# MoE second layer: the last two hidden chunks run block by block, with per-block hand-over of the outputs to bias, weighting and row adds

A Trainium2 kernel in raw Bass, reviewed for correctness before it was run.

## The reference

~~~python
import numpy as np
import jax
import jax.numpy as jnp
def _softmax(x, axis=-1):
    return jax.nn.softmax(x, axis=axis)
def _gelu(x):
    return jax.nn.gelu(x, approximate=True)
def _silu(x):
    return jax.nn.silu(x)
def _sigmoid(x):
    return jax.nn.sigmoid(x)
def _layernorm(x, axis=-1, eps=1e-05):
    m = jnp.mean(x, axis=axis, keepdims=True)
    v = jnp.var(x, axis=axis, keepdims=True)
    return (x - m) / jnp.sqrt(v + eps)
def _scatter_add(tgt, idx, src, axis=0):
    return tgt.at[idx].add(src)
def _segment_sum(src, seg, n):
    return jax.ops.segment_sum(src, seg, n)
kernel_name = 'mk_seq_preln_d1_jaxref_r4_629980'
def setup_inputs(seed: int=0):
    np.random.seed(seed)
    _w = jnp.asarray
    def _L0_attn_setup():
        import jax, jax.numpy as jnp
        import numpy as np
        HID = 512
        HEADS = 16
        HD = HID // HEADS
        EPS = 1e-06
        def _heads(x, b, s):
            return x.reshape(b, s, HEADS, HD).transpose(0, 2, 1, 3)
        key = jax.random.key(seed)
        ks = jax.random.split(key, 9)
        s = 1.0 / np.sqrt(HID)
        return {'hidden_states': jax.random.normal(ks[0], (4, 1024, HID), jnp.float32), 'q_w': jax.random.normal(ks[1], (HID, HID), jnp.float32) * s, 'q_b': jnp.zeros((HID,), jnp.float32), 'k_w': jax.random.normal(ks[2], (HID, HID), jnp.float32) * s, 'k_b': jnp.zeros((HID,), jnp.float32), 'v_w': jax.random.normal(ks[3], (HID, HID), jnp.float32) * s, 'v_b': jnp.zeros((HID,), jnp.float32), 'o_w': jax.random.normal(ks[4], (HID, HID), jnp.float32) * s, 'o_b': jnp.zeros((HID,), jnp.float32)}
    _L0_attn_in = _L0_attn_setup()
    def _L0_ffn_setup():
        import math
        import jax, jax.numpy as jnp
        import numpy as np
        NUM_EXPERTS = 8
        TOP_K = 2
        CAP_FACTOR = 1.25
        D_MODEL = 512
        D_HIDDEN = 2048
        B, S = (4, 512)
        key = jax.random.key(seed)
        ks = jax.random.split(key, 6)
        x = jax.random.normal(ks[0], (B, S, D_MODEL), dtype=jnp.float32)
        gating_w = jax.random.normal(ks[1], (D_MODEL, NUM_EXPERTS), dtype=jnp.float32) * (1.0 / math.sqrt(D_MODEL))
        w1 = jax.random.normal(ks[2], (NUM_EXPERTS, D_MODEL, D_HIDDEN), dtype=jnp.float32) * (1.0 / math.sqrt(D_MODEL))
        b1 = jnp.zeros((NUM_EXPERTS, D_HIDDEN), dtype=jnp.float32)
        w2 = jax.random.normal(ks[3], (NUM_EXPERTS, D_HIDDEN, D_MODEL), dtype=jnp.float32) * (1.0 / math.sqrt(D_HIDDEN))
        b2 = jnp.zeros((NUM_EXPERTS, D_MODEL), dtype=jnp.float32)
        return {'x': x, 'gating_w': gating_w, 'w1': w1, 'b1': b1, 'w2': w2, 'b2': b2}
    _L0_ffn_in = _L0_ffn_setup()
    _d = {'L0_attn_hidden_states': _L0_attn_in['hidden_states'], 'L0_attn_q_w': _L0_attn_in['q_w'], 'L0_attn_q_b': _L0_attn_in['q_b'], 'L0_attn_k_w': _L0_attn_in['k_w'], 'L0_attn_k_b': _L0_attn_in['k_b'], 'L0_attn_v_w': _L0_attn_in['v_w'], 'L0_attn_v_b': _L0_attn_in['v_b'], 'L0_attn_o_w': _L0_attn_in['o_w'], 'L0_attn_o_b': _L0_attn_in['o_b'], 'L0_ffn_gating_w': _L0_ffn_in['gating_w'], 'L0_ffn_w1': _L0_ffn_in['w1'], 'L0_ffn_b1': _L0_ffn_in['b1'], 'L0_ffn_w2': _L0_ffn_in['w2'], 'L0_ffn_b2': _L0_ffn_in['b2']}
    _x0 = _d['L0_attn_hidden_states']
    _d['L0_attn_hidden_states'] = jax.random.normal(jax.random.fold_in(jax.random.key(seed), 1), (4, 1024, 512), dtype=_x0.dtype)
    del _x0
    return _d
def reference(L0_attn_hidden_states, L0_attn_q_w, L0_attn_q_b, L0_attn_k_w, L0_attn_k_b, L0_attn_v_w, L0_attn_v_b, L0_attn_o_w, L0_attn_o_b, L0_ffn_gating_w, L0_ffn_w1, L0_ffn_b1, L0_ffn_w2, L0_ffn_b2):
    def _L0_attn_ref(hidden_states, q_w, q_b, k_w, k_b, v_w, v_b, o_w, o_b):
        import jax, jax.numpy as jnp
        import numpy as np
        HID = 512
        HEADS = 16
        HD = HID // HEADS
        EPS = 1e-06
        def _heads(x, b, s):
            return x.reshape(b, s, HEADS, HD).transpose(0, 2, 1, 3)
        b, s, _ = hidden_states.shape
        q = _heads(hidden_states @ q_w.T + q_b, b, s)
        k = _heads(hidden_states @ k_w.T + k_b, b, s)
        v = _heads(hidden_states @ v_w.T + v_b, b, s)
        qp = jax.nn.elu(q) + 1.0
        kp = jax.nn.elu(k) + 1.0
        kv = jnp.einsum('bhsd,bhse->bhde', kp, v)
        z = jnp.einsum('bhsd,bhd->bhs', qp, kp.sum(axis=2))[..., None]
        attn = jnp.einsum('bhsd,bhde->bhse', qp, kv) / (z + EPS)
        out = attn.transpose(0, 2, 1, 3).reshape(b, s, HID)
        return out @ o_w.T + o_b
    def _L0_ffn_ref(x, gating_w, w1, b1, w2, b2):
        import math
        import jax, jax.numpy as jnp
        import numpy as np
        NUM_EXPERTS = 8
        TOP_K = 2
        CAP_FACTOR = 1.25
        D_MODEL = 512
        D_HIDDEN = 2048
        B, S = (4, 512)
        b, s, d = x.shape
        x_flat = x.reshape(-1, d)
        T = x_flat.shape[0]
        num_items = T * TOP_K
        capacity = int(math.ceil(num_items / NUM_EXPERTS * CAP_FACTOR))
        gates = jax.nn.softmax(x_flat @ gating_w, axis=-1)
        topk_w, topk_idx = jax.lax.top_k(gates, TOP_K)
        norm_w = topk_w / (jnp.sum(topk_w, axis=-1, keepdims=True) + 1e-08)
        flat_e = topk_idx.reshape(-1)
        flat_t = jnp.repeat(jnp.arange(T, dtype=jnp.int32), TOP_K)
        flat_w = norm_w.reshape(-1)
        onehot = (flat_e[:, None] == jnp.arange(NUM_EXPERTS)[None, :]).astype(jnp.int32)
        pos_all = jnp.cumsum(onehot, axis=0) - 1
        position = jnp.take_along_axis(pos_all, flat_e[:, None].astype(jnp.int32), axis=1)[:, 0]
        valid = position < capacity
        pos_scatter = jnp.where(valid, position, capacity)
        buf = jnp.zeros((NUM_EXPERTS, capacity, d), dtype=x.dtype)
        buf = buf.at[flat_e, pos_scatter].set(x_flat[flat_t], mode='drop')
        h = jnp.maximum(jnp.einsum('ecd,edh->ech', buf, w1) + b1[:, None, :], 0.0)
        out_e = jnp.einsum('ech,ehd->ecd', h, w2) + b2[:, None, :]
        pos_gather = jnp.minimum(position, capacity - 1)
        gathered = out_e[flat_e, pos_gather]
        w_eff = jnp.where(valid, flat_w, 0.0)
        out_flat = jnp.zeros_like(x_flat).at[flat_t].add(gathered * w_eff[:, None])
        return out_flat.reshape(b, s, d)
    x = L0_attn_hidden_states
    x = x + _L0_attn_ref(_layernorm(x, axis=-1), L0_attn_q_w, L0_attn_q_b, L0_attn_k_w, L0_attn_k_b, L0_attn_v_w, L0_attn_v_b, L0_attn_o_w, L0_attn_o_b)
    x = x + _L0_ffn_ref(_layernorm(x, axis=-1), L0_ffn_gating_w, L0_ffn_w1, L0_ffn_b1, L0_ffn_w2, L0_ffn_b2)
    return x
_drawn_inputs = setup_inputs
def setup_inputs(seed=0):
    import zlib
    import numpy as np
    out = dict(_drawn_inputs(seed))
    spreads = {'L0_attn_q_b': (0.0, 0.685),
     'L0_attn_k_b': (0.0, 0.8),
     'L0_attn_v_b': (0.0, 0.1),
     'L0_attn_o_b': (0.0, 0.1),
     'L0_ffn_b1': (0.0, 0.1),
     'L0_ffn_b2': (0.0, 0.1)}
    factors = {'L0_attn_q_w': 3.376}
    for name, (base, spread) in spreads.items():
        noise = np.random.default_rng([zlib.crc32(name.encode()), seed]).standard_normal(out[name].shape)
        drawn = base * np.exp(spread * noise) if base else spread * noise
        out[name] = jnp.asarray(drawn.astype(out[name].dtype))
    for name, factor in factors.items():
        out[name] = (out[name] * factor).astype(out[name].dtype)
    return out
~~~

## The kernel before

This version passed the check below.

Parts that the change does not touch are left out, as marked.

~~~python
from contextlib import ExitStack
import concourse.bass as bass
from concourse import mybir
F32 = mybir.dt.float32
F32R = mybir.dt.float32r
I32 = mybir.dt.int32
ALU = mybir.AluOpType
ACT = mybir.ActivationFunctionType
AX = mybir.AxisListType
P = 128
HEAD_DIM = 32
LN_EPS = 1e-5
Z_EPS = 1e-6
W_EPS = 1e-8
CAPACITY_NUM, CAPACITY_DEN = 5, 4
TOP_K = 2
PAD = 1024
PAD_SLOTS = 512
def moe_block(nc, x_in, wq_t, bq, wk_t, bk, wv_t, bv, wo_t, bo, gate_w, w1, b1, w2, b2, out):
    B, S, D = x_in.shape
    E, _, HID = w1.shape
    T = B * S
    NT = S // P
    KC = D // P
    G = KC
    HPG = P // HEAD_DIM
    CAP = T * TOP_K * CAPACITY_NUM // (E * CAPACITY_DEN)
    STRIDE = CAP + P
    SLOTS = E * STRIDE
    BT = 4
    TT = BT * P
    MC = HID // P
    PAIRS = MC // 2
    HB = S // 512
    R = NT * E
    ROUTE_STEPS = 36 + NT
    TPE = 3
    XRING = 4
    RRING = 3
    QSLOTS = 3
# ... lines 41 to 43 left out
    normed = nc.dram_tensor("normed", [T + PAD, D], F32).ap()
    normed_t = normed[0:T, :].rearrange("(b t p) d -> b t p d", b=B, p=P)
    table = nc.dram_tensor("slot_table", [SLOTS + PAD_SLOTS, 2], F32).ap()
    ctx = ExitStack()
    with ctx:
        def sb(name, shape, dt=F32, scope=ctx):
            return scope.enter_context(nc.sbuf_tensor(name, shape, dt))
        def sem(name):
            return ctx.enter_context(nc.semaphore(name))
        bank = [ctx.enter_context(nc.psum_tensor(f"bank{i}", [P, 512], F32)) for i in range(8)]
# ... lines 54 to 57 left out
        FOURS, EXTRA, BEFORE, PACKED, COUNT = range(5)
# ... lines 59 to 61 left out
        grid_i = sb("grid_i", [P, 2, E, TPE], I32)
        b1_all = sb("b1_all", [P, E, MC])
        b1_cur = sb("b1_cur", [P, MC])
        b2_cur = sb("b2_cur", [P, D])
        tab_g = sb("tab_g", [P, BT, 2])
        tab_s = sb("tab_s", [P, BT, 2])
        pa = ExitStack()
        sa = lambda name, shape, dt=F32: sb(name, shape, dt, pa)
        whi, wlo = {}, {}
        for c in "kv":
# ... lines 72 to 174 left out
        NTILES = B * NT
        W = P + HPG
        Z0 = 3 * R
        QC = HB * KC
        N_ATT = B * QC
        MATRICES = "vkqo"
        MATRIX_STEPS = (2, 2, 5, 8)
        STATS, NORM, TURN_X, VK, KV, QUERY = 0, 1, 2, 3, 4, 6
        RESIDUAL, NUM, TURN_A, OUT, TURN_N, LOGIT = 13, 13, 14, 15, 16, 16
        KVD = NT + KV
        ROUTE = NT + LOGIT
        STEPS = NTILES + LOGIT
        LAST_KEYS = NTILES + VK - OUT
        COUNTS, SCATTER = 3, 5
        EARLY_BATCHES = 2
        EARLY_TABLE = (EARLY_BATCHES - 1) * NT + ROUTE + SCATTER + 4
        EARLY_TURN = {EARLY_TABLE + 3: (0, 1), EARLY_TABLE + 4: (2, 3)}
        EARLY_W1 = {EARLY_TABLE - 1: 0, EARLY_TABLE + 5: 1}
        EARLY_W1_AT = {2 * j - 4: j for j in range(2, PAIRS)}
        EARLY_W2_AT = {2 * j - 1: j for j in range(1, PAIRS)}
        def tile_at(t, lag):
            v = t - lag
            return v if 0 <= v < NTILES else None
        def batch_at(t, lag):
            b, rest = divmod(t - lag, NT)
            return b if rest == 0 and 0 <= b < B else None
        def logit_bank(b):
            return bank[5] if b < B - 1 else bank[3]
        def out_bank(v):
            return bank[7] if v < LAST_KEYS else bank[2] if v < NTILES - NT else bank[4]
        def q_slot(half):
            return (half + 1) % QSLOTS
        carrier = n_("carrier")
        planned, plan_ready = n_("planned"), n_("plan_ready")
        def carry(eng):
            eng.sem_inc(carrier, 1)
        def tiles_of(eng, e):
            n = eng.value_load(plan[0:1, slice(e, e + 1) if isinstance(e, int) else bass.ds(e, 1)],
                               min_val=0, max_val=64 * (TPE * E + 1) + 63)
            return (n >> 4) & 3, (n >> 2) & 3, n & 3, n >> 6
        def matrix_half(m, half):
            return stage[:, m % 2, 1024 * half:1024 * (half + 1)].rearrange("p (c d) -> p c d", c=KC // 2)
        def alloc_b():
            names = {}
# ... lines 219 to 226 left out
            b("et_hi", [P, KC, TT], F32R)
            b("et_lo", [P, KC, TT], F32R)
            b("xg", [P, BT, D])
            b("h32", [P, 2, TT])
            b("h_hi", [P, 4, TT], F32R)
            b("h_lo", [P, 4, TT], F32R)
            raw("w2_raw", [P, MC, D])
            b("w2_lo", [P, MC, D], F32R)
            b("w2_hi", [P, MC, D], F32R)
            b("ys", [P, BT, D])
            return names
        pa.close()
        nb = alloc_b()
        w1_hi, w1_lo, w2_hi, w2_lo = (nb[k] for k in ("w1_hi", "w1_lo", "w2_hi", "w2_lo"))
        w1_raw, w2_raw = nb["w1_raw"], nb["w2_raw"]
        xg, et_hi, et_lo, h32, h_hi, h_lo = (nb[k] for k in ("xg", "et_hi", "et_lo", "h32", "h_hi", "h_lo"))
        ys = nb["ys"]
        w1_landed = [n_(f"w1_landed{j}") for j in range(PAIRS)]
        w2_landed = [n_(f"w2_landed{j}") for j in range(PAIRS)]
        w1_split_hi, w1_ready = n_("w1_split_hi"), n_("w1_ready")
        w2_split_hi, w2_ready = n_("w2_split_hi"), n_("w2_ready")
        b1_landed, b1_copied = n_("b1_landed"), n_("b1_copied")
        b2_landed = n_("b2_landed")
        tabg_landed, tabs_copied = n_("tabg_landed"), n_("tabs_copied")
        gathered = [n_(f"gathered{i}") for i in range(BT)]
        added = [n_(f"added{i}") for i in range(BT)]
        adds_done = n_("adds_done")
        et_full, et_split_hi, et_ready = n_("et_full"), n_("et_split_hi"), n_("et_ready")
        h_full, h32_done, h_split_hi, h_ready = n_("h_full"), n_("h32_done"), n_("h_split_hi"), n_("h_ready")
        mm2_done = n_("mm2_done")
        y_read, y_done = n_("y_read"), n_("y_done")
        ctx.enter_context(pb)
        h_bank = bank[1:3]
        et_bank = bank[3:5]
        y_bank = [bank[i] for i in (0, 5, 6, 7)]
        LAG = 2
        TURN = 11
        EARLY_NEXT = 13
        W1_AT = {2 * j + 4: j for j in range(6)}
        W2_AT = {2 * j + 7: j for j in range(5)}
        block = ctx.enter_context(nc.Block())
        @block.sync
        def _(sp):
            def load_x(v):
                if v >= XRING:
                    sp.wait_ge(xn_done, v - XRING + 1)
                sp.dma_start(xb[:, v % XRING, :], xrows[v // NT, v % NT]).then_inc(x_landed[v % XRING], 16)
            def load_residual(v):
                if v >= RRING:
                    sp.wait_ge(x1_done, v - RRING + 1)
                sp.dma_start(xr[:, v % RRING, :], xrows[v // NT, v % NT]).then_inc(r_landed[v % RRING], 16)
            def load_matrix(m, w):
                if m >= 2:
                    sp.wait_ge(st_lo, 2 * (m - 1))
                for half in range(2):
                    sp.dma_start(matrix_half(m, half), w[256 * half:256 * (half + 1), :].rearrange("(c p) d -> p c d", p=P)) \
                        .then_inc(st_landed[2 * (m % 2) + half], 16)
            def store_rows(v):
                sp.wait_ge(x1_done, v + 1)
# ... lines 286 to 322 left out
            for t in range(1, STEPS):
# ... lines 324 to 333 left out
                if t == NTILES + KV:
                    sp.wait_ge(k_full, NTILES)
                    for j in range(PAIRS):
                        load_w1(0, j)
                    load_b2(0)
# ... lines 339 to 347 left out
            sp.wait_ge(o_full, NTILES)
            for j in range(5, PAIRS):
                load_w2(0, j)
            sp.wait_ge(plan_ready, 1)
            with sp.Fori(0, E - 1) as e:
                _, _, extra, before = tiles_of(sp, e)
                g = before + extra
                for s in range(1, MC + LAG, 2):
                    if s < MC:
                        sp.wait_ge(h_full, MC * g + s + 1)
                        carry(sp)
                        load_w1(e + 1, s // 2)
                    if s > LAG:
                        sp.wait_ge(mm2_done, MC * g + s - LAG + 1 + 4)
                        carry(sp)
                        load_w2(e + 1, s // 2 - 1)
                sp.wait_ge(y_read, BT * (g + 1) + 1)
                carry(sp)
                load_b2(e + 1)
        @block.gpsimd
        def _(pool):
# ... lines 369 to 392 left out
                pool.wait_ge(done, v + 1)
                nc.gpsimd.tensor_scalar(tmp_, var, LN_EPS, None, ALU.add).then_inc(step_done, 1)
                pool.wait_ge(step_done, v + 1)
                nc.gpsimd.tensor_tensor(out_, tmp_, nhalf[:], ALU.pow).then_inc(ready, 1)
            def load_table(e, t):
                at_ = (slice(e, e + 1) if isinstance(e, int) else bass.ds(e, 1),
                       slice(t, t + 1) if isinstance(t, int) else bass.ds(t, 1))
                first = pool.value_load(rows[0:1, at_[0], at_[1], 0], min_val=0, max_val=SLOTS + PAD_SLOTS - 3 * P)
                last = pool.value_load(rows[0:1, at_[0], at_[1], 1], min_val=0, max_val=SLOTS + PAD_SLOTS - P)
                carry(pool)
                nc.gpsimd.dma_start(tab_g[:, 0:3, :], table[bass.ds(first, 3 * P), :].rearrange("(h p) c -> p h c", p=P)) \
                    .then_inc(tabg_landed, 16)
                nc.gpsimd.dma_start(tab_g[:, 3, :], table[bass.ds(last, P), :]).then_inc(tabg_landed, 16)
            def gather(g):
                pool.wait_ge(tabg_landed, 32 * (g + 1))
                pool.wait_ge(et_full, KC * g + 1)
                carry(pool)
                for h in range(BT):
                    nc.gpsimd.indirect_dma_start(
                        out=xg[:, h, :], out_offset=None, in_=normed,
                        in_offset=bass.IndirectOffsetOnAxis(ap=tab_g[:, h, 0:1].bitcast(I32), axis=0),
                    ).then_inc(gathered[h], 16)
            def keep_table(g):
                for h in range(BT):
                    pool.wait_ge(gathered[h], 16 * (g + 1))
                carry(pool)
                nc.gpsimd.tensor_copy(tab_s[:], tab_g[:]).then_inc(tabs_copied, 1)
                pool.wait_ge(tabs_copied, g + 1)
            def add_rows(g):
                pool.wait_ge(y_done, BT * (g + 1))
                carry(pool)
                for h in range(BT):
                    nc.gpsimd.indirect_dma_start(
                        out=out, out_offset=bass.IndirectOffsetOnAxis(ap=tab_s[:, h, 0:1].bitcast(I32), axis=0),
                        in_=ys[:, h, :], in_offset=None, compute_op=ALU.add,
                    ).then_inc(added[h], 16)
                for h in range(BT):
                    pool.wait_ge(added[h], 16 * (g + 1))
                pool.sem_inc(adds_done, 1)
            pool.sem_inc(adds_done, 1)
            def scatter(b, c, first):
                pool.wait_ge(rec_done, TOP_K * b + c + 1)
                for i in range(first, first + NT // 2):
                    nc.gpsimd.indirect_dma_start(
                        out=table, out_offset=bass.IndirectOffsetOnAxis(ap=slot_i[:, c, i:i + 1], axis=0),
                        in_=rec[:, c, i, :], in_offset=None, bounds_check=SLOTS - 1, oob_is_err=False,
                    ).then_inc(scattered[(NT * c + i) % 4], 16)
            def scatter_landed(b):
                for q in range(4):
                    pool.wait_ge(scattered[q], 16 * (TOP_K * NT // 4) * (b + 1))
                pool.sem_inc(recs_free, 1)
            for t in range(STEPS):
                v = tile_at(t, RESIDUAL)
                if v is not None:
                    if v == 0:
                        pool.wait_ge(small_landed, 80)
                    pool.wait_ge(r_landed[v % RRING], 16 * (v // RRING + 1))
                    nc.gpsimd.tensor_tensor(xr[:, v % RRING, :], xr[:, v % RRING, :], bob[:], ALU.add) \
                        .then_inc(bo_added, 1)
                v = tile_at(t, OUT)
                if v is not None:
                    norm_scale(v, mv2_done, mv2[:, 1:2], ve2[:], rstd2[:], ve2_done, rstd2_done)
# ... lines 455 to 469 left out
                if t == EARLY_TABLE + 1:
# ... lines 471 to 475 left out
                    pool.wait_ge(tabg_landed, 32)
                    for h in range(BT):
                        nc.gpsimd.indirect_dma_start(
                            out=xg[:, h, :], out_offset=None, in_=normed[0:EARLY_BATCHES * S, :],
# ... lines 480 to 486 left out
            for c in range(TOP_K):
                for first in (0, NT // 2):
                    scatter(B - 1, c, first)
            scatter_landed(B - 1)
            for i in range(2):
# ... lines 492 to 514 left out
        def _(act):
# ... lines 516 to 527 left out
            def w2_split(e, j):
                act.wait_ge(w2_landed[j], 16 * e + 16)
                nc.scalar.activation(w2_hi[:, 2 * j:2 * j + 2, :], w2_raw[:, 2 * j:2 * j + 2, :], ACT.Copy) \
                    .then_inc(w2_split_hi, 1)
            def rows_hi(g, k):
# ... lines 533 to 535 left out
            def y_weight(g, h):
                act.wait_ge(tabs_copied, g + 1)
                act.wait_ge(y_read, BT * g + h + 2)
                nc.scalar.activation(ys[:, h, :], ys[:, h, :], ACT.Copy, scale=tab_s[:, h, 1:2]).then_inc(y_done, 1)
            def b1_load(e, before):
                src = b1_all[:, e, :] if isinstance(e, int) else b1_all[:, bass.ds(e, 1), :].rearrange("p a c -> p (a c)")
                act.wait_ge(h32_done, MC * before + 2)
                carry(act)
                nc.scalar.activation(b1_cur[:], src, ACT.Copy).then_inc(b1_copied, 1)
                act.wait_ge(b1_copied, e + 1)
                carry(act)
            def relu(g, mm):
                act.wait_ge(h_full, MC * g + mm + 1)
                act.wait_ge(h_ready, MC * g + mm + 1)
                nc.scalar.activation(h32[:, mm % 2, :], h_bank[mm % 2][:], ACT.Relu, bias=b1_cur[:, mm:mm + 1]) \
                    .then_inc(h32_done, 1)
            def tile(e, g, final, last):
                split = final and not last
                for mm in range(4, MC):
                    relu(g, mm)
                    if split and mm in W1_AT:
                        w1_split(e + 1, W1_AT[mm])
                    if split and mm in W2_AT:
                        w2_split(e + 1, W2_AT[mm])
                tile_end(e, g, split, last)
            def tile_end(e, g, split, last):
                act.wait_ge(h_full, MC * (g + 1))
                rows_hi(g + 1, 0)
                rows_hi(g + 1, 1)
                rows_hi(g + 1, 2)
                rows_hi(g + 1, 3)
                if split:
                    b1_load(e + 1, g + 1)
                    w1_split(e + 1, 6)
                    w2_split(e + 1, 5)
                for h in range(BT):
                    y_weight(g, h)
                if last:
                    return
                relu(g + 1, 0)
                if split:
# ... lines 577 to 659 left out
            early_weights(1)
            for mm in range(2, MC):
                relu(0, mm)
                early_weights(mm)
            act.wait_ge(plan_ready, 1)
            tile_end(0, 0, False, False)
            def expert(e, last):
                _, _, extra, before = tiles_of(act, e)
                with act.Fori(0, TPE - 1) as t:
                    with act.If(t < extra):
                        tile(e, before + t, False, False)
                tile(e, before + extra, True, last)
            with act.Fori(0, E - 1) as e:
                expert(e, False)
            expert(E - 1, True)
        @block.vector
        def _(dve):
            ve_ = nc.vector
            dve.sem_inc(h_ready, 2)
            dve.sem_inc(y_read, 1)
            dve.sem_inc(et_ready, 1)
# ... lines 681 to 699 left out
            dve.wait_ge(const_done, 3)
            def matrix_lo(m):
                for half in range(2):
                    two = slice(2 * half, 2 * half + 2)
                    dve.wait_ge(st_hi, 2 * m + half + 1)
                    ve_.tensor_tensor(wlo[MATRICES[m]][:, two, :], matrix_half(m, half),
                                      whi[MATRICES[m]][:, two, :].bitcast(F32), ALU.subtract).then_inc(st_lo, 1)
            def split_lo(src, dst, hi, done):
                ve_.tensor_tensor(dst, src[:].rearrange("p (c t) -> p c t", c=KC), hi.bitcast(F32),
                                  ALU.subtract).then_inc(done, 1)
            def w1_lo_part(e, j):
                dve.wait_ge(w1_split_hi, PAIRS * e + j + 1)
                cols = slice(256 * j, 256 * (j + 1))
                ve_.tensor_tensor(w1_lo[:, :, cols], w1_raw[:, :, cols], w1_hi[:, :, cols].bitcast(F32),
                                  ALU.subtract).then_inc(w1_ready, 1)
            def w2_lo_part(e, j):
                dve.wait_ge(w2_split_hi, PAIRS * e + j + 1)
                two = slice(2 * j, 2 * j + 2)
                ve_.tensor_tensor(w2_lo[:, two, :], w2_raw[:, two, :], w2_hi[:, two, :].bitcast(F32),
                                  ALU.subtract).then_inc(w2_ready, 1)
            def rows_lo(g, k):
                dve.wait_ge(et_split_hi, KC * g + k + 1)
                src = h_bank[k % 2] if isinstance(g, int) and g == 0 else et_bank[k % 2]
                ve_.tensor_tensor(et_lo[:, k, :], src[:], et_hi[:, k, :].bitcast(F32), ALU.subtract) \
                    .then_inc(et_ready, 1)
            def y_bias(e, g):
                dve.wait_ge(b2_landed, 16 * (e + 1))
                dve.wait_ge(adds_done, g + 1)
                for h in range(BT):
                    dve.wait_ge(mm2_done, MC * (g + 1) + 4)
                    ve_.tensor_tensor(ys[:, h, :], y_bank[h][:], b2_cur[:], ALU.add).then_inc(y_read, 1)
            def hidden(g, mm):
                v = MC * g + mm
                dve.wait_ge(h32_done, v + 3)
                dve.wait_ge(mm2_done, v + 1)
                ve_.tensor_copy(h_hi[:, mm % 4, :], h32[:, mm % 2, :]).then_inc(h_split_hi, 1)
                dve.wait_ge(h_split_hi, v + 1)
                ve_.tensor_tensor(h_lo[:, mm % 4, :], h32[:, mm % 2, :], h_hi[:, mm % 4, :].bitcast(F32),
                                  ALU.subtract).then_inc(h_ready, 1)
            def tile(e, g, final, last):
                split = final and not last
                for mm in range(4, MC):
                    hidden(g, mm)
                    if split and mm in W1_AT:
                        w1_lo_part(e + 1, W1_AT[mm])
                    if split and mm in W2_AT:
                        w2_lo_part(e + 1, W2_AT[mm])
                tile_end(e, g, split, last)
            def tile_end(e, g, split, last):
                rows_lo(g + 1, 0)
                rows_lo(g + 1, 1)
                rows_lo(g + 1, 2)
                rows_lo(g + 1, 3)
                if split:
                    w1_lo_part(e + 1, 6)
                    w2_lo_part(e + 1, 5)
                y_bias(e, g)
                if last:
                    return
                hidden(g + 1, 0)
                if split:
# ... lines 761 to 839 left out
            def attention(v):
                dve.wait_ge(num_full, v + 1)
                sides = ((bank[6][:, 0:(G - 1) * W], slice(0, G - 1)), (bank[5][:, Z0:Z0 + W], slice(G - 1, G)))
                for src, gs in sides:
                    ve_.tensor_scalar(zi[:, 0, gs, :], src.rearrange("p (g c) -> p g c", c=W)[:, :, P:W], Z_EPS,
# ... lines 845 to 852 left out
                for src, gs in sides:
                    ng = gs.stop - gs.start
                    ins = ve_.tensor_tensor(
                        at[:, v % 2, P * gs.start:P * gs.stop].rearrange("p (g h c) -> p g h c", h=HPG, c=HEAD_DIM),
                        src.rearrange("p (g c) -> p g c", c=W)[:, :, 0:P].rearrange("p g (h c) -> p g h c", h=HPG),
                        zi[:, 1, gs, :].unsqueeze(3).to_broadcast([P, ng, HPG, HEAD_DIM]), ALU.mult)
                ins.then_inc(at_done, 1)
            PARTS = (1, 6, 8, NT + 4, 9, 8)
            def stepper(b, part):
                k = [ROUTE_STEPS * b + sum(PARTS[:part]), 0]
                def step(ins):
                    k[1] += 1
                    ins.then_inc(route, 1)
                    dve.wait_ge(route, k[0] + k[1])
                return step, k
            def col(c):
                return m[:, c, :]
            def wide(ap):
                return ap.unsqueeze(2).to_broadcast([P, NT, E])
            efw = ef[:].unsqueeze(1).to_broadcast([P, NT, E])
            def read_logits(b):
# ... lines 874 to 943 left out
            for t in range(STEPS):
                v = tile_at(t, TURN_X)
                if v is not None:
                    cols = slice(P * (v % NT), P * (v % NT + 1))
                    dve.wait_ge(xt_hi_done, v + 1)
                    split_lo(bank[0], xt_lo[:, :, cols], xt_hi[:, :, cols], xt_lo_done)
# ... lines 950 to 1031 left out
            k = [0]
            def planning(ins):
                k[0] += 1
                ins.then_inc(planned, 1)
                dve.wait_ge(planned, k[0])
            rows_of = plan_f[:, COUNT, 0:E]
# ... lines 1038 to 1043 left out
            planning(ve_.memset(fours, -3.0))
            for blocks, test in ((3, ALU.is_gt), (4, ALU.is_le), (6, ALU.is_gt), (7, ALU.is_gt), (8, ALU.is_le),
                                 (8, ALU.is_le), (9, ALU.is_gt)):
                planning(ve_.scalar_tensor_tensor(out=fours, in0=rows_of, scalar=float(blocks * P), in1=fours,
                                                  op0=test, op1=ALU.add))
            for blocks in (4, 8):
                planning(ve_.scalar_tensor_tensor(out=extra, in0=rows_of, scalar=float(blocks * P), in1=extra,
                                                  op0=ALU.is_gt, op1=ALU.add))
            for e in range(E):
# ... lines 1053 to 1069 left out
            dve.wait_ge(plan_ready, 1)
            for mm in range(6, MC):
                hidden(0, mm)
                early_weights(mm)
            tile_end(0, 0, False, False)
            def expert(e, last):
                _, _, extra_, before = tiles_of(dve, e)
                with dve.Fori(0, TPE - 1) as t:
                    with dve.If(t < extra_):
                        tile(e, before + t, False, False)
                tile(e, before + extra_, True, last)
            with dve.Fori(0, E - 1) as e:
                expert(e, False)
            expert(E - 1, True)
        @block.tensor
        def _(pe):
            mm_ = nc.tensor.matmul
            pe.sem_inc(mm2_done, 4)
            pe.sem_inc(et_full, 1)
            pe.wait_ge(const_done, 3)
            pe.wait_ge(dconst_done, 3)
            def product(out_, left, right, n, first=True, last=True):
                for c in range(n):
                    lh, ll = left(c)
                    rh, rl = right(c)
                    mm_(out_, lh, rh, start=(first and c == 0), stop=False)
                    mm_(out_, lh, rl, start=False, stop=False)
                    ins = mm_(out_, ll, rh, start=False, stop=(last and c == n - 1))
                return ins
            def turn(dst, src):
                for c in range(KC):
                    ins = nc.tensor.transpose(dst[:, P * c:P * (c + 1)], src[:, P * c:P * (c + 1)], ident[:])
                return ins
            def rows_turned(g, k0):
                if k0 == 0:
                    for h in range(BT):
                        pe.wait_ge(gathered[h], 16 * (g + 1))
                pe.wait_ge(et_ready, KC * g + k0 + 1)
                for k in (k0, k0 + 1):
                    for h in range(BT):
                        ins = nc.tensor.transpose(et_bank[k % 2][:, P * h:P * (h + 1)], xg[:, h, P * k:P * (k + 1)],
                                                  ident[:])
                    ins.then_inc(et_full, 1)
            def rows_turned_early(k):
                if k == 0:
                    for h in range(BT):
                        pe.wait_ge(gathered[h], 16)
                    pe.wait_ge(qp_done, N_ATT)
                    pe.wait_ge(x1_done, NTILES - NT)
                if k >= 2:
                    pe.wait_ge(et_ready, k)
                for h in range(BT):
                    ins = nc.tensor.transpose(h_bank[k % 2][:, P * h:P * (h + 1)], xg[:, h, P * k:P * (k + 1)], ident[:])
                ins.then_inc(et_full, 1)
            def first_layer(e, g, s, blocks):
                if s % 2 == 0:
                    pe.wait_ge(w1_ready, PAIRS * e + s // 2 + 1)
                pe.wait_ge(h32_done, MC * g + s + 1)
                if s == 0:
                    pe.wait_ge(et_ready, KC * g + KC + 1)
                cols = slice(P * s, P * (s + 1))
                product(h_bank[s % 2][:, 0:P * blocks], lambda k: (w1_hi[:, k, cols], w1_lo[:, k, cols]),
                        lambda k: (et_hi[:, k, 0:P * blocks], et_lo[:, k, 0:P * blocks]), KC).then_inc(h_full, 1)
            def second_layer(e, g, n, blocks):
                if n % 2 == 0:
                    pe.wait_ge(w2_ready, PAIRS * e + n // 2 + 1)
                pe.wait_ge(h_ready, MC * g + n + 3)
                if n == 0:
                    pe.wait_ge(y_read, BT * g + 1)
                for h in range(blocks):
                    toks = slice(P * h, P * (h + 1))
                    ins = product(y_bank[h][:], lambda k: (h_hi[:, n % 4, toks], h_lo[:, n % 4, toks]),
                                  lambda k: (w2_hi[:, n, :], w2_lo[:, n, :]), 1, first=(n == 0), last=(n == MC - 1))
                ins.then_inc(mm2_done, 1)
            def tile(e, g, blocks):
                for s in range(MC + LAG):
                    if s < MC:
                        first_layer(e, g, s, blocks)
                    if s == TURN:
                        rows_turned(g + 1, 0)
                    if s >= LAG:
                        second_layer(e, g, s - LAG, blocks)
                    if s == MC:
                        rows_turned(g + 1, 2)
            def counts(b):
                pe.wait_ge(cnt_done, b + 1)
                c2 = cnt[:].rearrange("p t e -> p (t e)")
                mm_(logit_bank(b)[:, R:2 * R], upper[:], c2, start=True, stop=True)
                mm_(logit_bank(b)[:, 2 * R:3 * R], ones[:], c2, start=True, stop=True).then_inc(cum_full, 1)
            def routing_bank(t, cums_before):
                if t > NUM:
                    pe.wait_ge(at_done, min(NTILES, t - NUM))
                if t >= ROUTE:
                    pe.wait_ge(lg_read, min(B - 1, (t - ROUTE) // NT + 1))
                if cums_before >= ROUTE + COUNTS:
                    pe.wait_ge(cum_read, min(B - 1, (cums_before - ROUTE - COUNTS) // NT + 1))
            for t in range(STEPS):
                v = tile_at(t, VK)
                if v is not None:
                    toks = slice(P * (v % NT), P * (v % NT + 1))
                    rows_ = lambda k: (xt_hi[:, k, toks], xt_lo[:, k, toks])
                    pe.wait_ge(st_lo, 2)
                    pe.wait_ge(xt_lo_done, v + 1)
                    if v >= 1:
                        pe.wait_ge(v_done, v)
                    product(bank[2][:], rows_, lambda k: (whi["v"][:, k, :], wlo["v"][:, k, :]), KC).then_inc(v_full, 1)
                b = batch_at(t, ROUTE + COUNTS)
                if b is not None:
                    routing_bank(t, t - 1)
                    counts(b)
                v = tile_at(t, TURN_X)
                if v is not None:
                    pe.wait_ge(xn_done, v + 1)
                    if t > TURN_N:
# ... lines 1184 to 1188 left out
                if v is not None:
# ... lines 1190 to 1194 left out
                    if v >= NTILES - NT:
                        pe.wait_ge(kvd_done, 2 * B)
                    product(out_bank(v)[:], lambda k: (at_hi[:, v % 2, k, :], at_lo[:, v % 2, k, :]),
                            lambda k: (whi["o"][:, k, :], wlo["o"][:, k, :]), KC).then_inc(o_full, 1)
                v = tile_at(t, TURN_N)
                if v is not None:
# ... lines 1201 to 1206 left out
                if v is not None:
# ... lines 1208 to 1211 left out
                    elif v >= 1:
                        pe.wait_ge(kt_done, v)
                    product(bank[1][:], rows_, lambda k: (whi["k"][:, k, :], wlo["k"][:, k, :]), KC).then_inc(k_full, 1)
                v = tile_at(t, TURN_A)
                if v is not None:
# ... lines 1217 to 1222 left out
                if t == NTILES + LOGIT - 1:
                    first_layer(0, 0, 1, BT)
                v = tile_at(t, LOGIT)
                if v is not None:
# ... lines 1227 to 1234 left out
                    for k in range(KC):
                        ins = mm_(logit_bank(b)[:, E * i:E * (i + 1)], nt[:, k, :], gw[:, k, :], start=(k == 0),
                                  stop=(k == KC - 1))
                    ins.then_inc(lg_full, 1)
                v = tile_at(t, NUM)
                if v is not None:
# ... lines 1241 to 1245 left out
                    for g in range(G):
                        q_ = qp[:, q_slot(half), g, P * (v % 4):P * (v % 4 + 1)]
                        dst = bank[6][:, W * g:W * (g + 1)] if g < G - 1 else bank[5][:, Z0:Z0 + W]
                        ins = mm_(dst, q_, kvd[:, b % 2, g, :], start=True, stop=True)
                    ins.then_inc(num_full, 1)
                v = tile_at(t, KV)
                if v is not None:
                    i = v % NT
                    pe.wait_ge(kp_done, v + 1)
                    pe.wait_ge(v_done, v + 1)
                    if i == 0 and v >= NT:
                        pe.wait_ge(kvd_done, 2 * (v // NT))
                    for g in range(G):
                        dst = bank[3 + g // 2][:, (P + 1) * (g % 2):(P + 1) * (g % 2 + 1)]
                        ins = mm_(dst, kp[:, v % 2, P * g:P * (g + 1)], vx[:, v % 2, g, :],
                                  start=(i == 0 and g % 2 == 0), stop=(i == NT - 1), skip_group_check=True)
                    ins.then_inc(kv_acc, 1)
                r = tile_at(t, QUERY)
                if r is not None:
                    o, h = r % KC, (r // KC) % HB
                    pe.wait_ge(st_lo, 6)
                    pe.wait_ge(xt_lo_done, 4 * (r // KC) + 4)
                    pe.wait_ge(kt_done, min(NTILES, t - VK + 1))
                    if r >= 1:
                        pe.wait_ge(qp_done, r)
                    product(bank[1][:], lambda k: (whi["q"][:, k, P * o:P * (o + 1)], wlo["q"][:, k, P * o:P * (o + 1)]),
                            lambda k: (xt_hi[:, k, 512 * h:512 * (h + 1)], xt_lo[:, k, 512 * h:512 * (h + 1)]),
                            KC).then_inc(q_full, 1)
                for k in EARLY_TURN.get(t, ()):
                    rows_turned_early(k)
                if t == NTILES + LOGIT - 2:
                    first_layer(0, 0, 0, BT)
            for s in range(2, MC + LAG):
                if s < MC:
                    first_layer(0, 0, s, BT)
                if s == EARLY_NEXT:
                    pe.wait_ge(cum_read, B)
                    rows_turned(1, 0)
                second_layer(0, 0, s - LAG, BT)
                if s == 3:
                    counts(B - 1)
                if s == MC:
                    rows_turned(1, 2)
            pe.wait_ge(plan_ready, 1)
            with pe.Fori(0, E) as e:
                fours, threes, _, before = tiles_of(pe, e)
                with pe.Fori(0, 2) as t:
                    with pe.If(t < fours):
                        tile(e, before + t, BT)
                with pe.Fori(0, TPE) as t:
                    with pe.If(t < threes):
                        tile(e, before + fours + t, BT - 1)
_INS = ["hidden_states", "q_w", "q_b", "k_w", "k_b", "v_w", "v_b", "o_w", "o_b"]
_FFN = ["gating_w", "w1", "b1", "w2", "b2"]
def kernel(**inputs):
    import numpy as _np
    import concourse.bacc as _bacc
    from concourse import mybir as _mybir
    from concourse.bass_utils import run_bass_kernel_spmd as _run
    nc = _bacc.Bacc("TRN2", target_bir_lowering=False, num_devices=1)
    arrays, args = {}, []
    for name in [f"L0_attn_{n}" for n in _INS] + [f"L0_ffn_{n}" for n in _FFN]:
        a = _np.asarray(inputs[name])
        if name in ("L0_attn_q_w", "L0_attn_k_w", "L0_attn_v_w", "L0_attn_o_w"):
            a = a.T
        a = _np.ascontiguousarray(a)
        arrays[f"{name}_dram"] = a
        args.append(nc.dram_tensor(f"{name}_dram", a.shape, _mybir.dt.from_np(a.dtype), kind="ExternalInput").ap())
    x = inputs["L0_attn_hidden_states"]
    b, s, d = x.shape
    out = nc.dram_tensor("out_dram", (b * s + PAD, d), _mybir.dt.float32, kind="ExternalOutput").ap()
    moe_block(nc, *args, out)
    r = _run(nc, [arrays], core_ids=[0])
    return r.results[0]["out_dram"][0:b * s].reshape(b, s, d)
~~~

## The change

The tail of the second FFN layer is reordered so that each 128-token block finishes its last two hidden chunks before the next block starts. A new semaphore, `y_full`, tells the Vector engine when a block's bank is complete, so the bias add, the gate weighting and the accumulating scatter of early blocks overlap the remaining matmuls. `add_rows` likewise issues each block's DMA as soon as that block has been weighted, instead of waiting for all four.

~~~diff
--- before.py
+++ after.py
@@ -252,9 +252,9 @@
         added = [n_(f"added{i}") for i in range(BT)]
         adds_done = n_("adds_done")
         et_full, et_split_hi, et_ready = n_("et_full"), n_("et_split_hi"), n_("et_ready")
         h_full, h32_done, h_split_hi, h_ready = n_("h_full"), n_("h32_done"), n_("h_split_hi"), n_("h_ready")
-        mm2_done = n_("mm2_done")
+        mm2_done, y_full = n_("mm2_done"), n_("y_full")
         y_read, y_done = n_("y_read"), n_("y_done")
         ctx.enter_context(pb)
         h_bank = bank[1:3]
         et_bank = bank[3:5]
@@ -418,11 +418,11 @@
                 carry(pool)
                 nc.gpsimd.tensor_copy(tab_s[:], tab_g[:]).then_inc(tabs_copied, 1)
                 pool.wait_ge(tabs_copied, g + 1)
             def add_rows(g):
-                pool.wait_ge(y_done, BT * (g + 1))
-                carry(pool)
                 for h in range(BT):
+                    pool.wait_ge(y_done, BT * g + h + 1)
+                    carry(pool)
                     nc.gpsimd.indirect_dma_start(
                         out=out, out_offset=bass.IndirectOffsetOnAxis(ap=tab_s[:, h, 0:1].bitcast(I32), axis=0),
                         in_=ys[:, h, :], in_offset=None, compute_op=ALU.add,
                     ).then_inc(added[h], 16)
@@ -725,9 +725,9 @@
             def y_bias(e, g):
                 dve.wait_ge(b2_landed, 16 * (e + 1))
                 dve.wait_ge(adds_done, g + 1)
                 for h in range(BT):
-                    dve.wait_ge(mm2_done, MC * (g + 1) + 4)
+                    dve.wait_ge(y_full, BT * g + h + 1)
                     ve_.tensor_tensor(ys[:, h, :], y_bank[h][:], b2_cur[:], ALU.add).then_inc(y_read, 1)
             def hidden(g, mm):
                 v = MC * g + mm
                 dve.wait_ge(h32_done, v + 3)
@@ -1129,29 +1129,41 @@
                     pe.wait_ge(et_ready, KC * g + KC + 1)
                 cols = slice(P * s, P * (s + 1))
                 product(h_bank[s % 2][:, 0:P * blocks], lambda k: (w1_hi[:, k, cols], w1_lo[:, k, cols]),
                         lambda k: (et_hi[:, k, 0:P * blocks], et_lo[:, k, 0:P * blocks]), KC).then_inc(h_full, 1)
+            def block_product(n, h):
+                toks = slice(P * h, P * (h + 1))
+                return product(y_bank[h][:], lambda k: (h_hi[:, n % 4, toks], h_lo[:, n % 4, toks]),
+                               lambda k: (w2_hi[:, n, :], w2_lo[:, n, :]), 1, first=(n == 0), last=(n == MC - 1))
             def second_layer(e, g, n, blocks):
                 if n % 2 == 0:
                     pe.wait_ge(w2_ready, PAIRS * e + n // 2 + 1)
                 pe.wait_ge(h_ready, MC * g + n + 3)
                 if n == 0:
                     pe.wait_ge(y_read, BT * g + 1)
                 for h in range(blocks):
-                    toks = slice(P * h, P * (h + 1))
-                    ins = product(y_bank[h][:], lambda k: (h_hi[:, n % 4, toks], h_lo[:, n % 4, toks]),
-                                  lambda k: (w2_hi[:, n, :], w2_lo[:, n, :]), 1, first=(n == 0), last=(n == MC - 1))
+                    ins = block_product(n, h)
                 ins.then_inc(mm2_done, 1)
+            def second_layer_end(e, g, blocks):
+                pe.wait_ge(w2_ready, PAIRS * e + PAIRS)
+                pe.wait_ge(h_ready, MC * g + MC + 2)
+                for h in range(blocks):
+                    block_product(MC - 2, h)
+                    ins = block_product(MC - 1, h)
+                    if h < 2:
+                        ins.then_inc(y_full, 1)
+                ins.then_inc(mm2_done, 2)
             def tile(e, g, blocks):
                 for s in range(MC + LAG):
                     if s < MC:
                         first_layer(e, g, s, blocks)
                     if s == TURN:
                         rows_turned(g + 1, 0)
-                    if s >= LAG:
+                    if LAG <= s < MC:
                         second_layer(e, g, s - LAG, blocks)
                     if s == MC:
                         rows_turned(g + 1, 2)
+                        second_layer_end(e, g, blocks)
             def counts(b):
                 pe.wait_ge(cnt_done, b + 1)
                 c2 = cnt[:].rearrange("p t e -> p (t e)")
                 mm_(logit_bank(b)[:, R:2 * R], upper[:], c2, start=True, stop=True)
@@ -1280,13 +1292,15 @@
                     first_layer(0, 0, s, BT)
                 if s == EARLY_NEXT:
                     pe.wait_ge(cum_read, B)
                     rows_turned(1, 0)
-                second_layer(0, 0, s - LAG, BT)
+                if s < MC:
+                    second_layer(0, 0, s - LAG, BT)
                 if s == 3:
                     counts(B - 1)
                 if s == MC:
                     rows_turned(1, 2)
+                    second_layer_end(0, 0, BT)
             pe.wait_ge(plan_ready, 1)
             with pe.Fori(0, E) as e:
                 fours, threes, _, before = tiles_of(pe, e)
                 with pe.Fori(0, 2) as t:
~~~

## The check

The check is the build for the chip, then a run in the instruction-level simulator with its race detector on. The run must end, and the outputs must be finite and agree with the reference within bounds. The ways it can end:

A. it passes
B. a data race: two accesses to the same memory (SBUF, PSUM or DRAM) that nothing orders, a PSUM bank conflict among them
C. a semaphore race: a wait that different increments can meet, or an increment or clear that is not ordered with a wait and can change what the wait sees
D. deadlock or hang: instructions wait on each other for ever, whether the build finds the cycle, the simulator stops, or the run times out
E. NaN or inf turns up in an output or on the way
F. wrong values: finite, but they differ from the reference by more than the check allows
G. a read of memory that was never written or still holds another tile's data, or an access out of bounds
H. the build refuses the kernel: no space, an operand or instruction that the hardware rules do not allow, or a check of the builder such as low-precision accumulation
I. the chip stops the program with an error

## The review, before the run

**`y_full`, increments against waits.** This semaphore is new, so every use of it is in the diff. PE increments it only in `second_layer_end`, under `if h < 2: ins.then_inc(y_full, 1)`. The closing increment, `ins.then_inc(mm2_done, 2)`, goes to a different semaphore. That gives two increments per tile, whether `blocks` is 3 or 4. No engine seeds `y_full`; the visible start-up seeds are for `mm2_done`, `et_full`, `h_ready`, `y_read`, `et_ready` and `adds_done`.

The consumer is `dve.wait_ge(y_full, BT * g + h + 1)` for `h` in 0..3, which expects four per tile. For g = 0 the waits are 1, 2, 3 and 4, and tile 0 supplies 2. DVE passes h = 0 and h = 1, then stops at `y_full >= 3`.

**Can a later tile supply the missing two?** The next increment is in `second_layer_end` of g = 1, so PE would have to get there.
- DVE has made two `y_bias` increments, so `y_read` is 1 (seed) + 2 = 3.
- ACT is in `tile_end(0, 0, ...)`. `y_weight(0, 2)` waits for `y_read >= 4`, so ACT stops before `relu(1, 0)`.
- PE can run `first_layer` for s = 0 and 1 of g = 1, since `et_ready` reaches 9 through the `rows_lo` calls placed before `y_bias`. At s = 2 it needs `h32_done >= 19`. That requires `relu(1, 0)`, which ACT has not reached.
- Past that, `second_layer` n = 0 needs `y_read >= 5`, which is also unreachable.
- Pool stops in `add_rows(0)` at `y_done >= 3`.

DVE waits for PE, while PE waits for ACT and ACT for DVE. The cycle closes on the first tile, before any data-dependent trip count matters.

**`mm2_done`.** n = 0..13 give 14 increments and the tail gives 2, so a tile still adds 16. `hidden(1, 2)` waits for 19, which the tail meets by reaching 20. The SP waits `MC * g + s - LAG + 1 + 4` top out at 16g + 20, also met. Safe.

**Loop bounds.** `LAG <= s < MC` covers n = 0..13 and the tail covers 14 and 15. The peeled tile uses `s < MC` from s = 2, with the same coverage. Safe.

**Tail waits on PE.** `h_ready >= MC * g + MC + 2` is the seed of 2 plus all sixteen `hidden` calls. `w2_ready >= PAIRS * e + PAIRS` is the same bound the old n = 14 used. `rows_turned(g + 1, 2)` now precedes n = 14, but the `rows_lo` results it needs do not depend on that product. Safe.

**PSUM.** `y_bank` is banks 0, 5, 6, 7. DVE reads bank 0 while PE writes bank 5 or later, so they never share a bank. Matmuls complete in program order (the Trainium skill, "TensorE: Matmul & The Clock Gate"), so an increment on a block's last matmul covers both chunks. Start flags remain on n = 0 only. Safe.

**`h_hi`/`h_lo` slots.** The tail reads slots 2 and 3. Their next writers, `hidden(g + 1, 2)` and `hidden(g + 1, 3)`, need the tail's `mm2_done`. Safe.

**`ys` and `tab_s`.** `y_done` rises in h order from ACT alone, so `BT * g + h + 1` names the right block. `adds_done` still follows all four `added` waits, so neither buffer is overwritten early. The four accumulating DMAs could already be in flight together before the change. Safe.

**Numerics and layout.** Chunk order within each bank is unchanged, as are the operands. Safe.

The place that deserves the least trust is the increment rule in `second_layer_end` against the four waits in `y_bias`. A repair would have the last block also raise `y_full` by 2. That suits three-block tiles as well. Alternatively, wait on `y_full >= 2 * g + h + 1` for h < 2 and on `mm2_done >= MC * (g + 1) + 4` for the rest.

Chances: A 1%, B 1%, C 1%, D 94%, E 0.5%, F 0.5%, G 0.5%, H 1%, I 0.5%.

Forecast: D

## The result

The version deadlocked.

~~~text
DeadlockException: Deadlock detected!
simulate(): machine quiescent with 32 timeline(s) still parked — deadlock:
  core 0 I-10167: parked on DeviceAcquire { device: Engine { engine: PE, component: WAIT_STAGE }, role: OTHER, parts: DeviceParts { mask: 65535, mode: 0 } }
  core 0 I-10167: parked on SemWait { wait: SyncWait { sync_type: semaphore, id: 225, ant_name: Some("h32_done"), wait_mode: sem_ge_reg, wait_value: None, wait_reg: Some("PE_tmp_10164") }, receive_overhead_ns: 29 }
  core 0 I-10168: parked on DeviceAcquire { device: Engine { engine: PE, component: WAIT_STAGE }, role: OTHER, parts: DeviceParts { mask: 65535, mode: 0 } }
  core 0 I-10169: parked on DeviceAcquire { device: Engine { engine: PE, component: WAIT_STAGE }, role: OTHER, parts: DeviceParts { mask: 65535, mode: 0 } }
  core 0 I-10170: parked on DeviceAcquire { device: Engine { engine: PE, component: WAIT_STAGE }, role: OTHER, parts: DeviceParts { mask: 65535, mode: 0 } }
  core 0 I-10171: parked on DeviceAcquire { device: Engine { engine: PE, component: WAIT_STAGE }, role: OTHER, parts: DeviceParts { mask: 65535, mode: 0 } }
  core 0 I-10172: parked on DeviceAcquire { device: Engine { engine: PE, component: WAIT_STAGE }, role: OTHER, parts: DeviceParts { mask: 65535, mode: 0 } }
  core 0 I-10173: parked on DeviceAcquire { device: Engine { engine: PE, component: WAIT_STAGE }, role: OTHER, parts: DeviceParts { mask: 65535, mode: 0 } }
  core 0 I-10174: parked on DeviceAcquire { device: Engine { engine: PE, component: WAIT_STAGE }, role: OTHER, parts: DeviceParts { mask: 65535, mode: 0 } }
  core 0 I-1175: parked on SemWait { wait: SyncWait { sync_type: semaphore, id: 231, ant_name: Some("y_done"), wait_mode: sem_ge_imm, wait_value: Some(3), wait_reg: None }, receive_overhead_ns: 8 }
  core 0 I-2308: parked on SemWait { wait: SyncWait { sync_type: semaphore, id: 230, ant_name: Some("y_read"), wait_mode: sem_ge_imm, wait_value: Some(4), wait_reg: None }, receive_overhead_ns: 8 }
  core 0 I-2310: parked on DeviceAcquire { device: Engine { engine: Activation, component: WAIT_STAGE }, role: OTHER, parts: DeviceParts { mask: 65535, mode: 0 } }
  core 0 I-373: parked on SemWait { wait: SyncWait { sync_type: semapho
~~~

## The repair

A later version passed the same check. Against the failing version:

~~~diff
--- before.py
+++ after.py
@@ -720,19 +720,22 @@
             def rows_lo(g, k):
                 dve.wait_ge(et_split_hi, KC * g + k + 1)
                 src = h_bank[k % 2] if isinstance(g, int) and g == 0 else et_bank[k % 2]
                 ve_.tensor_tensor(et_lo[:, k, :], src[:], et_hi[:, k, :].bitcast(F32), ALU.subtract) \
                     .then_inc(et_ready, 1)
             def y_bias(e, g):
                 dve.wait_ge(b2_landed, 16 * (e + 1))
                 dve.wait_ge(adds_done, g + 1)
                 for h in range(BT):
-                    dve.wait_ge(y_full, BT * g + h + 1)
+                    if h < 2:
+                        dve.wait_ge(y_full, 2 * g + h + 1)
+                    else:
+                        dve.wait_ge(mm2_done, MC * (g + 1) + 4)
                     ve_.tensor_tensor(ys[:, h, :], y_bank[h][:], b2_cur[:], ALU.add).then_inc(y_read, 1)
             def hidden(g, mm):
                 v = MC * g + mm
                 dve.wait_ge(h32_done, v + 3)
                 dve.wait_ge(mm2_done, v + 1)
                 ve_.tensor_copy(h_hi[:, mm % 4, :], h32[:, mm % 2, :]).then_inc(h_split_hi, 1)
                 dve.wait_ge(h_split_hi, v + 1)
                 ve_.tensor_tensor(h_lo[:, mm % 4, :], h32[:, mm % 2, :], h_hi[:, mm % 4, :].bitcast(F32),
                                   ALU.subtract).then_inc(h_ready, 1)
~~~

## Why

**The fault.** The producer and the consumer of `y_full` count differently. In `second_layer_end`, PE raises it only under `if h < 2: ins.then_inc(y_full, 1)`, which is two increments per tile. The closing `ins.then_inc(mm2_done, 2)` raises another semaphore. In `y_bias`, DVE runs `dve.wait_ge(y_full, BT * g + h + 1)` for all four `h`, so it expects four per tile. No visible line seeds `y_full`.

**Order in the code.**
- DVE: in `tile_end(0, 0, False, False)`, `y_bias` stands before `hidden(g + 1, 0)`.
- ACT: in its `tile_end`, the `y_weight` loop stands before `relu(g + 1, 0)`.
- PE: in tile 1, `first_layer` at s = 2 stands before that tile's `second_layer_end`, the next place that raises `y_full`.

**Events for g = 0.** The peeled tail leaves `y_full` at 2.
- DVE passes the waits for 1 and 2, adds the bias for two blocks and leaves `y_read` at its seed of 1 plus 2, which is 3. It then needs `y_full` at 3.
- ACT's `y_weight(0, 2)` needs `y_read` at 0 + 2 + 2 = 4. The tool shows `y_read` with `wait_value: Some(4)`.
- ACT has weighted two blocks, so `y_done` is 2. Pool's `add_rows(0)` needs 3 for h = 2. The tool shows `y_done` with `wait_value: Some(3)`.
- PE enters tile 1. At s = 2 it needs `h32_done` at 16 + 2 + 1 = 19, whose last increment comes from `relu(1, 0)`. The tool shows PE parked on `h32_done`, waiting on a register value.

DVE therefore waits for PE's next tail, PE for ACT's next `relu`, and ACT for DVE's third bias add. Pool only waits behind ACT. The other PE lines in the message are parked on `WAIT_STAGE`: one carries the id of the waiting instruction itself, I-10167, and the rest, I-10168 to I-10174, are instructions queued behind it.

**The repair.** It changes only the wait in `y_bias`.
- For `h < 2` it uses `dve.wait_ge(y_full, 2 * g + h + 1)`. At two increments per tile, the values 2g + 1 and 2g + 2 are exactly what blocks 0 and 1 of tile g produce.
- For `h` of 2 and 3 it returns to the old `dve.wait_ge(mm2_done, MC * (g + 1) + 4)`. The seed of 4, fourteen increments from `second_layer` and two from the tail give 20 after tile 0, so it is met once the last block is complete. It also holds for three-block tiles.

Both halves are needed. The new stride alone would still ask `y_full` for 2g + 3 and 2g + 4, which only the next tile's tail supplies. The `mm2_done` branch alone would free tile 0, but with the stride left at `BT * g` tile 1 would wait for 5 while `y_full` reaches only 4.

This is a cure. Each wait now names an increment that comes no earlier than the last matmul into its bank, so the read of `y_bank[h]` stays ordered after the matmuls.

**What has nothing to do with it.** The per-block wait in `add_rows`, the loop bounds `LAG <= s < MC` and `s < MC`, `block_product` and the reordered tail are all unchanged in the version that passed.

**Not settled.** The message is cut off, so DVE's own wait is not legible, and the value in PE's register is not printed. The seed of `h32_done` and the calls of `add_rows` are in lines left out. The two printed immediates fit g = 0 and h = 2 exactly. No timing is shown, so any gain in speed is not shown either.

## On a chip

A chip would hang too, since the third increment of `y_full` lies behind waits that themselves depend on it, whatever the timing. The Trainium skill's page "Debugging Trainium Hangs" lists an unsatisfiable set of semaphore waits among the causes of a hang, which ends as an execution timeout. This rests on that page and on the count in the code; no chip run is shown.

## The review in hindsight

The forecast was right. The deciding step was to count the new semaphore per tile: "That gives two increments per tile, whether `blocks` is 3 or 4", set against a consumer that "expects four per tile". The review then asked whether a later tile could supply the rest and placed DVE, ACT, PE and Pool. It predicted `y_read >= 4` for ACT, `y_done >= 3` for Pool and a PE wait on `h32_done`. The tool printed the first two values and the third semaphore.

Its second proposed repair is the one that passed. One question is left open in the first: "have the last block also raise `y_full` by 2". That block's last matmul already carries `ins.then_inc(mm2_done, 2)`, and no printed line attaches two increments to one instruction, so whether the builder accepts that was not checked. That repair is not run.

## What to carry to other kernels

When a change gives a wait a new semaphore, count the increments per trip under every `if` on the producer side, and compare that number with the stride in the consumer's wait. A stride such as `BT * g` is right only if the producer raises the semaphore by `BT` in total per trip. If the count is short, follow each engine in code order to see whether the next trip can supply the rest. Even where it can, the last trip has none to follow it. Where the next increment itself depends on the blocked engine, the shortfall hangs on the first trip whose wait asks for more than has been raised.
